# A change to a kernel

A Trainium2 kernel in raw Bass. Each change is traced through the code before it is run; then its result is given, and at the end why.

## The inputs

From the reference program:

~~~python
kernel_name = 'mk_conv_attn_hybrid_d4_conv_nchw96_051e06'
~~~

The reference program's inputs, by name, type and shape:

~~~text
x: float32 [4, 96, 56, 56]
L0_conv_pos_w: float32 [96, 1, 3, 3]
L0_conv_pos_b: float32 [96]
L0_conv_n1_w: float32 [96]
L0_conv_n1_b: float32 [96]
L0_conv_qkv_w: float32 [288, 96]
L0_conv_qkv_b: float32 [288]
L0_conv_lepe_w: float32 [96, 1, 5, 5]
L0_conv_lepe_b: float32 [96]
L0_conv_op_w: float32 [96, 96]
L0_conv_op_b: float32 [96]
L0_conv_n2_w: float32 [96]
L0_conv_n2_b: float32 [96]
L0_conv_fc1_w: float32 [384, 96]
L0_conv_fc1_b: float32 [384]
L0_conv_fc2_w: float32 [96, 384]
L0_conv_fc2_b: float32 [96]
L1_conv_W_in: float32 [96, 384]
L1_conv_b_in: float32 [384]
L1_conv_w_dw: float32 [192, 1, 3, 3]
L1_conv_b_dw: float32 [192]
L1_conv_A_log: float32 [768, 16]
L1_conv_Dp: float32 [768]
L1_conv_W_x: float32 [768, 38]
L1_conv_W_delta: float32 [6, 768]
L1_conv_b_delta: float32 [768]
L1_conv_ln_g: float32 [192]
L1_conv_ln_b: float32 [192]
L1_conv_W_out: float32 [192, 96]
L2_attn_Wqkv: float32 [96, 288]
L2_attn_bqkv: float32 [288]
L2_attn_Wff: float32 [96, 96]
L2_attn_bff: float32 [96]
L2_ffn_W1: float32 [384, 96]
L2_ffn_b1: float32 [384]
L2_ffn_W2: float32 [96, 384]
L2_ffn_b2: float32 [96]
L3_attn_Wqkv: float32 [96, 288]
L3_attn_bqkv: float32 [288]
L3_attn_Wff: float32 [96, 96]
L3_attn_bff: float32 [96]
L3_ffn_W1: float32 [384, 96]
L3_ffn_b1: float32 [384]
L3_ffn_W2: float32 [96, 384]
L3_ffn_b2: float32 [96]
~~~

## The kernel

This version passes the check below. Parts that the changes do not touch are left out, as marked.

~~~python
from contextlib import ExitStack
import concourse.bass as bass
from concourse import mybir
F32 = mybir.dt.float32
F16 = mybir.dt.float16
BF16 = mybir.dt.bfloat16
F8 = mybir.dt.float8e5
ALU = mybir.AluOpType
ACT = mybir.ActivationFunctionType
AXX = mybir.AxisListType.X
B, C, HW = 4, 96, 56
L = HW * HW
CH = 8 * HW
NCH = L // CH
HALVES = ((0, 4), (4, NCH))
HEADS, HD = 3, 32
NEG = -1.0e30
D2, D4, NS, DR = 192, 768, 16, 6
KT = D4 // 128
G = 4
NG = NS // G
STEPS = KT * NG
PAD = 6
PW = HW + 2 * PAD - 2
QW = 60
# ... lines 26 to 33 stand in the diff
    ("fc1_wT", 96, 384), ("fc1_b", 128, 3), ("fc2_wT", 128, 288), ("fc2_b", 96, 1),
    ("W_in", 96, 384), ("b_inA", 128, 2), ("b_inB", 64, 2), ("dwA", 128, 9), ("dwB", 64, 9),
    ("b_dwA", 128, 1), ("b_dwB", 64, 1), ("A_log", 128, 96), ("Dp", 128, 6), ("W_x", 128, 6 * 38),
    ("W_delta", 38, 768), ("b_delta", 128, 6), ("lnA", 128, 2), ("lnB", 64, 2), ("W_outA", 128, 96), ("W_outB", 64, 96),
]
for _l in ("2", "3"):
    PACK += [("WqT" + _l, 96, 97), ("Wk" + _l, 97, 96), ("Wv" + _l, 97, 96), ("Wff" + _l, 96, 96), ("bff" + _l, 96, 1),
             ("b1" + _l, 128, 3), ("b2" + _l, 96, 1)]
FFN_COLS = 384 + 288
AT, _at = {}, 0
# ... lines 44 to 47 left out
def hybrid_kernel(nc, x, packed, ffn_packed, onehot, masks1, masks2, out, upto=9):
    xf = x.rearrange("b c h w -> c b (h w)")
    of = out.rearrange("b c h w -> c b (h w)")
    x_save = nc.dram_tensor("x_save", (C, L), F32, kind="Internal").ap()
    xg_save = nc.dram_tensor("xg_save", (C, L), F32, kind="Internal").ap()
    top = ExitStack()
    def sem(name):
        return top.enter_context(nc.semaphore(name))
    names = set()
    def sbuf(stack, name, shape, dt=F32):
        while name in names:
            name += "_again"
        names.add(name)
        return stack.enter_context(nc.sbuf_tensor(name, shape, dt))
    with top:
        WP = sbuf(top, "WP", [128, PACKED])
        OH = sbuf(top, "OH", [96, 32 * 128], BF16)
# ... lines 65 to 77 left out
        PS = top.enter_context(nc.psum_tensor("PS", [128, 8, 512], F32))
        def w(name, a=0, b=None):
            p, at, m = AT[name]
            return WP[0:p, at + a:at + (m if b is None else b)]
        def banks(parts, half, rows=None):
            c0, c1 = HALVES[half]
            return PS[0:parts, c0:c1, 0:CH]
        def cols(t, half, parts=None):
            c0, c1 = HALVES[half]
            ap = t[:, c0 * CH:c1 * CH] if parts is None else t[0:parts, c0 * CH:c1 * CH]
            return ap.rearrange("p (c n) -> p c n", n=CH)
        def rows(t3, half, r0, q0):
            c0, c1 = HALVES[half]
            return t3[:, r0 + 8 * c0:r0 + 8 * c1, q0:q0 + HW]
        own = {e: sem("own_" + e) for e in ("act", "dve", "pool")}
        def chain(eng, name):
            count = [0]
            def link(ins):
                count[0] += 1
                ins.then_inc(own[name], 1)
                eng.wait_ge(own[name], count[0])
# ... lines 99 to 107 left out
        with nc.Block() as block:
# ... lines 109 to 114 left out
            def _(pe):
# ... lines 116 to 118 left out
                for j in range(3):
                    mm = pe.matmul(PS[0:128, 3 + j, 0:1], w("fc1_wT", 128 * j, 128 * j + 128), w("n2_b"),
                                   start=True, stop=True)
                mm.then_inc(prep_mm, 1)
# ... lines 123 to 127 left out
            def _(dve):
                link = chain(dve, "dve")
                dve.wait_ge(loaded, 48)
                link(dve.tensor_copy(identb[:, :], w("ident")))
                link(dve.tensor_scalar(qkvW[:, :], w("qkv_wT"), w("n1_w"), None, ALU.mult))
                link(dve.tensor_scalar(fc1W[:, :], w("fc1_wT"), w("n2_w"), None, ALU.mult))
                link(dve.tensor_tensor(Dsum[:, :], w("Dp", 0, 3), w("Dp", 3, 6), ALU.add))
                for i, l in enumerate("23"):
# ... lines 136 to 145 left out
                link(dve.tensor_scalar(qkvW[:, 96:192], qkvW[:, 96:192], HD ** -0.5, None, ALU.mult))
                link(dve.tensor_scalar(qkvB[:, 1:2], qkvB[:, 1:2], HD ** -0.5, None, ALU.mult))
                dve.wait_ge(prep_done, 1)
                link(dve.tensor_scalar(Aneg[:, :], Aneg[:, :], -1.0, None, ALU.mult))
        setup.close()
        last_sems = [loaded, prep_mm, prep_done, own["dve"], own["act"], own["pool"]]
        with nc.Block() as block:
            @block.sync
            def _(sp):
                clears(sp, last_sems)
        x_ready = sem("x_ready")
        mm = sem("matmuls")
        act_ev = sem("act_evacuated")
        dve_ev = sem("dve_evacuated")
# ... lines 160 to 166 stand in the diff
                def _(sp):
                    clears(sp, sems)
        def wave(pe, terms, waits=((), ()), out_parts=96, static=False):
            for half, (c0, c1) in enumerate(HALVES):
                for s, v in waits[half]:
                    pe.wait_ge(s, v)
                def one(c):
                    pairs = terms(c)
                    for i, (lhsT, rhs) in enumerate(pairs):
                        ins = pe.matmul(PS[0:out_parts, c, 0:CH] if isinstance(c, int) else
                                        PS[0:out_parts, bass.ds(c, 1), 0:CH].rearrange("p a n -> p (a n)"),
                                        lhsT, rhs, start=(i == 0), stop=(i == len(pairs) - 1))
                    ins.then_inc(mm, 1)
                if static:
                    for c in range(c0, c1):
                        one(c)
                else:
                    with pe.Fori(c0, c1) as c:
                        one(c)
        def chunk(t, parts):
            return lambda c: t[0:parts, bass.ds(c * CH, CH)]
        def split_rows(ap):
            return ap.rearrange("p (c r) w -> p c r w", r=8)
# ... lines 190 to 219 stand in the diff
                XP = sbuf(tmp, "XP", [C, 58 * 58])
# ... lines 221 to 227 stand in the diff
                def _(sp):
                    sp.wait_ge(ready, 1)
                    src = x.rearrange("b c h w -> c b h w")[:, bass.ds(b, 1), :, :].rearrange("c b h w -> c (b h) w")
                    sp.dma_start(XP3[:, 1:57, 1:57], src).then_inc(landed, 16)
                @block.gpsimd
                def _(pool):
                    pool.memset(XP[:, :], 0.0).then_inc(ready, 1)
                    for tap in range(9):
                        pool.tensor_scalar(posD[:, tap, :], w("ident", 0, 96)[0:96, :], w("pos_w", tap, tap + 1), None,
                                           ALU.mult).then_inc(ready, 1)
                    for t in (Q, Kp, Vp, V1):
                        pool.memset(t[:, :], 0.0).then_inc(ready, 1)
                    pool.wait_ge(landed, 16)
                    for h in range(2):
                        pool.wait_ge(act_ev, 1 + h)
                        o = rows(X[:, :].rearrange("c (h w) -> c h w", w=HW), h, 0, 0)
                        pool.tensor_tensor(o, o, rows(XP3, h, 1, 1), ALU.add).then_inc(x_ready, 1)
                @block.tensor
                def _(pe):
                    pe.wait_ge(ready, 10)
# ... lines 248 to 254 stand in the diff
                         [[(act_ev, 7 + h)] for h in range(2)])
                    wave(pe, lambda c: [(qkvW[:, 192:288], XM[:, bass.ds(c * CH, CH)])],
                         [[(dve_ev, 5 + h)] for h in range(2)])
                @block.scalar
                def _(act):
                    for h in range(2):
                        act.wait_ge(mm, HALVES[h][1])
                        nc.scalar.activation(cols(X, h), banks(96, h), ACT.Identity, bias=w("pos_b")).then_inc(act_ev, 1)
                    ln_act(act, 1, XM, SQ, SD, "eps6", 0)
                    act.wait_ge(ready, 14)
                    for h in range(2):
                        act.wait_ge(mm, 21 + HALVES[h][1])
                        nc.scalar.activation(split_rows(rows(Q3, h, 0, 0)), bank_rows(96, h), ACT.Identity,
                                             bias=qkvB[:, 0:1]).then_inc(act_ev, 1)
                    for h in range(2):
                        act.wait_ge(mm, 35 + HALVES[h][1])
                        nc.scalar.activation(split_rows(rows(Vp3, h, PAD, PAD)), bank_rows(96, h), ACT.Identity,
                                             bias=qkvB[:, 2:3]).then_inc(act_ev, 1)
                @block.vector
                def _(dve):
                    link = chain(dve, "dve")
                    ln_dve(dve, link, 1, XM, SD, XM, 2, 0)
                    dve.wait_ge(ready, 14)
                    for h in range(2):
                        dve.wait_ge(mm, 28 + HALVES[h][1])
                        dve.tensor_scalar(split_rows(rows(Kp3, h, PAD, PAD)), bank_rows(96, h), qkvB[:, 1:2], None,
                                          ALU.add).then_inc(dve_ev, 1)
# ... lines 282 to 296 left out
        def attention(which, Q, Kp, Vp, V1, RES):
            NI, NJ = (7, 4) if which == 1 else (6, 6)
            NQ = 112 if which == 1 else 100
# ... lines 300 to 318 left out
            with ExitStack() as tmp:
# ... lines 320 to 322 left out
                VR = [sbuf(tmp, f"VR{n}", [C, NK]) for n in range(2)]
                VT = [sbuf(tmp, f"VT{n}", [100, NP, C]) for n in range(2)]
                Pr = sbuf(tmp, "Pr", [NQ, HEADS, NK])
                PT = sbuf(tmp, "PT", [100, HEADS, NP * NQ])
# ... lines 327 to 329 left out
                ON = sbuf(tmp, "ON", [NQ, C])
# ... lines 331 to 338 left out
                def _(pool):
                    def part(i, j):
                        t = i * NJ + j
                        pool.wait_ge(v_turned, t + 1)
                        if which == 1:
                            pool.tensor_copy(QT[j % 2][:, :].rearrange("c (h w) -> c h w", w=14),
                                             Q3[:, bass.ds(i * 8, 8), 14 * j:14 * j + 14]).then_inc(gathered, 1)
                            pool.tensor_copy(KTt[j % 2][:, :].rearrange("c (h w) -> c h w", w=20),
                                             Kp3[:, bass.ds(i * 8 + 3, 14), 14 * j + 3:14 * j + 23]).then_inc(gathered, 1)
                            pool.tensor_copy(VR[j % 2][:, :].rearrange("c (h w) -> c h w", w=20),
                                             Vp3[:, bass.ds(i * 8 + 3, 14), 14 * j + 3:14 * j + 23]).then_inc(gathered, 1)
# ... lines 350 to 357 left out
                def _(pe):
                    pe.wait_ge(mask_in, 16)
                    def scores(i, j):
# ... lines 361 to 369 left out
                        for n, k in enumerate(KC):
                            ins = pe.transpose(PS[0:k, 3, 96 * n:96 * n + 96], VR[j % 2][:, 100 * n:100 * n + k],
                                               w("ident")[0:96, 0:96])
                        ins.then_inc(v_turned, 1)
                    def turn(i, j):
                        t = i * NJ + j
                        pe.wait_ge(p_kept, t + 1)
                        for h in range(HEADS):
                            pe.wait_ge(exped, 3 * t + h + 4)
                            for n, k in enumerate(KC):
                                ins = pe.transpose(PS[0:k, 4 + h, NQ * n:NQ * n + NQ], Pr[:, h, 100 * n:100 * n + k],
                                                   w("ident")[0:NQ, 0:NQ])
                        ins.then_inc(p_turned, 1)
                    def turn_out(i, j):
                        pe.wait_ge(normed, i * NJ + j + 1)
                        pe.transpose(PS[0:96, 7, 128:128 + NQ], ON[:, :], w("ident")[0:NQ, 0:NQ]).then_inc(o_turned, 1)
                    def mix(i, j):
# ... lines 387 to 390 left out
                        for h in range(HEADS):
                            for n, k in enumerate(KC):
                                ins = pe.matmul(PS[0:NQ, 7, 32 * h:32 * h + 32], PT[0:k, h, NQ * n:NQ * n + NQ],
                                                VT[j % 2][0:k, n, 32 * h:32 * h + 32],
                                                start=(n == 0), stop=(n == NP - 1))
                        ins.then_inc(mixed, 1)
# ... lines 397 to 408 left out
                def _(act):
                    nc.scalar.preload_act_table(ACT.Exp)
                    with act.Fori(0, NI) as i:
                        for j in range(NJ):
                            t = i * NJ + j
                            act.wait_ge(p_turned, t + 1)
                            for h in range(HEADS):
                                act.wait_ge(maxed, 3 * t + h + 1)
                                nc.scalar.activation(Pr[:, h, :], PS[0:NQ, h, 0:NK], ACT.Exp,
                                                     bias=nmx[:, j % 2, h:h + 1],
# ... lines 419 to 421 left out
                            for k, n0, n1 in PIECES:
                                ins = nc.scalar.activation(PT[0:k, :, NQ * n0:NQ * n1], PS[0:k, 4:7, NQ * n0:NQ * n1],
                                                           ACT.Copy)
                            ins.then_inc(p_kept, 1)
                @block.vector
                def _(dve):
                    def take(i, j):
# ... lines 429 to 435 left out
                        for k, n0, n1 in PIECES:
                            ins = dve.tensor_copy(VT[j % 2][0:k, n0:n1, :].rearrange("p n c -> p (n c)"),
                                                  PS[0:k, 3, 96 * n0:96 * n1])
                        ins.then_inc(v_kept, 1)
                    def norm(i, j):
                        t = i * NJ + j
                        dve.wait_ge(exped, 3 * t + 6)
                        dve.reciprocal(rinv[:, j % 2, :], rsum[:, j % 2, :]).then_inc(own["dve"], 1)
                        dve.wait_ge(own["dve"], t + 1)
                        dve.wait_ge(mixed, t + 3)
                        for h in range(HEADS):
                            ins = dve.tensor_scalar(ON[:, 32 * h:32 * h + 32], PS[0:NQ, 7, 32 * h:32 * h + 32],
                                                    rinv[:, j % 2, h:h + 1], None, ALU.mult)
                        ins.then_inc(normed, 1)
                    def write(i, j):
                        dve.wait_ge(o_turned, i * NJ + j + 1)
                        if which == 1:
                            dst = V13[:, bass.ds(i * 8, 8), 14 * j:14 * j + 14]
# ... lines 454 to 458 left out
                    def body(i, first, last):
                        for j in range(NJ):
                            if not (first and j == 0):
                                write(*before(i, j))
                            if not (last and j == NJ - 1):
                                take(*after(i, j))
                            norm(i, j)
                    take(0, 0)
                    peeled(dve, body)
                    write(NI - 1, NJ - 1)
        def l0_tail(X, Q, Kp, Vp, Vp3, V1, RES3):
# ... lines 470 to 476 stand in the diff
                    for tap in range(25):
                        pool.tensor_scalar(lepeD[:, tap, :], w("ident", 0, 96)[0:96, :], w("lepe_w", tap, tap + 1), None,
                                           ALU.mult).then_inc(ready, 1)
                    for h in range(2):
                        pool.wait_ge(act_ev, 1 + h)
                        o = rows(RL.rearrange("c (h w) -> c h w", w=HW), h, 0, 0)
                        pool.tensor_tensor(o, o, rows(RES3, h, 0, 0), ALU.add).then_inc(x_ready, 1)
                @block.tensor
                def _(pe):
                    pe.wait_ge(ready, 25)
                    wave(pe, lambda c: [(lepeD[:, 5 * dy + dx, :],
# ... lines 488 to 494 stand in the diff
                    wave(pe, lambda c: [(w("fc2_wT", 96 * j, 96 * j + 96), HB[:, j, bass.ds(c * CH, CH)])
                                        for j in range(3)], [[(act_ev, 11 + h)] for h in range(2)])
                @block.scalar
                def _(act):
                    for h in range(2):
                        act.wait_ge(mm, HALVES[h][1])
                        nc.scalar.activation(cols(RL, h), banks(96, h), ACT.Identity, bias=w("lepe_b")).then_inc(act_ev, 1)
                    ln_act(act, 2, XM, SQ, SD, "eps6", 2)
                    for j in range(3):
                        for h in range(2):
                            act.wait_ge(mm, 28 + 7 * j + HALVES[h][1])
                            nc.scalar.activation(cols(HB[:, j, :], h), banks(128, h), ACT.Gelu,
                                                 bias=fc1B[:, j:j + 1]).then_inc(act_ev, 1)
                @block.vector
                def _(dve):
                    link = chain(dve, "dve")
                    for h in range(2):
                        dve.wait_ge(mm, 7 + HALVES[h][1])
                        dve.scalar_tensor_tensor(out=cols(X, h), in0=banks(96, h), scalar=w("op_b"), in1=cols(X, h),
                                                 op0=ALU.add, op1=ALU.add).then_inc(dve_ev, 1)
                    ln_dve(dve, link, 2, XM, SD, XM, 2, 2)
                    for h in range(2):
                        dve.wait_ge(mm, 49 + HALVES[h][1])
                        dve.scalar_tensor_tensor(out=cols(X, h), in0=banks(96, h), scalar=w("fc2_b"), in1=cols(X, h),
                                                 op0=ALU.add, op1=ALU.add).then_inc(dve_ev, 1)
        gn_sum = sem("gn_sum")
        gn_mean = sem("gn_mean")
        def l1_front(X, U, YF):
            with ExitStack() as tmp:
                XG = sbuf(tmp, "XG", [C, L])
                SC1 = sbuf(tmp, "SC1", [C, L])
# ... lines 526 to 533 left out
                def _(pool):
                    pool.memset(PA[:, :], 0.0).then_inc(ready, 1)
                    pool.memset(PB[:, :], 0.0).then_inc(ready, 1)
                    for tap in range(9):
                        pool.tensor_scalar(DA[:, tap, :], w("ident"), w("dwA", tap, tap + 1), None,
                                           ALU.mult).then_inc(ready, 1)
                        pool.tensor_scalar(DB[:, tap, :], w("ident")[0:64, :], w("dwB", tap, tap + 1), None,
                                           ALU.mult).then_inc(ready, 1)
                @block.sync
                def _(sp):
                    sp.dma_start(X[:, :], x_save).then_inc(landed, 16)
                    sp.wait_ge(x_ready, 1)
                    sp.dma_start(xg_save, XG[:, :]).then_inc(stored, 16)
                    sp.wait_ge(act_ev, 6)
                    sp.dma_start(U[64:128, 1, :], U[0:64, 0, :]).then_inc(landed, 16)
                    sp.dma_start(U[0:64, 2, :], U[64:128, 0, :]).then_inc(landed, 16)
                    sp.dma_start(U[64:128, 2, :], U[0:64, 1, :]).then_inc(landed, 16)
                    sp.wait_ge(landed, 64)
                    sp.wait_ge(stored, 16)
                @block.scalar
                def _(act):
                    link = chain(act, "act")
                    act.wait_ge(landed, 16)
                    nc.scalar.activation(SC1[:, :], X[:, :], ACT.Copy, accum_out=st[:, 0:1]).then_inc(gn_sum, 1)
# ... lines 558 to 565 left out
                    act.wait_ge(ready, 20)
                    for h in range(2):
                        act.wait_ge(mm, HALVES[h][1])
                        nc.scalar.activation(split_rows(rows(PA3, h, 1, 1)), bank_rows(128, h), ACT.Identity,
                                             bias=w("b_inA", 0, 1)).then_inc(act_ev, 1)
                    for h in range(2):
                        act.wait_ge(mm, 14 + HALVES[h][1])
                        nc.scalar.activation(cols(U[:, 0, :], h), banks(128, h), ACT.Silu,
                                             bias=w("b_dwA")).then_inc(act_ev, 1)
                    for h in range(2):
                        act.wait_ge(mm, 21 + HALVES[h][1])
                        nc.scalar.activation(cols(U[0:64, 1, :], h), banks(64, h), ACT.Silu,
                                             bias=w("b_dwB")).then_inc(act_ev, 1)
                @block.tensor
                def _(pe):
                    pe.wait_ge(gn_sum, 1)
                    pe.matmul(PS[0:96, 7, 0:1], w("group"), st[:, 0:1], start=True, stop=True).then_inc(gn_mean, 1)
                    pe.wait_ge(gn_sum, 2)
                    pe.matmul(PS[0:96, 7, 8:9], w("group"), st[:, 2:3], start=True, stop=True).then_inc(gn_mean, 1)
                    pe.wait_ge(x_ready, 1)
# ... lines 586 to 595 left out
                def _(dve):
# ... lines 597 to 599 left out
                    dve.wait_ge(own["act"], 2)
                    dve.tensor_scalar(XG[:, :], XG[:, :], st[:, 4:5], None, ALU.mult).then_inc(x_ready, 1)
                    dve.wait_ge(ready, 20)
                    for h in range(2):
                        dve.wait_ge(mm, 7 + HALVES[h][1])
                        dve.tensor_scalar(split_rows(rows(PB3, h, 1, 1)), bank_rows(64, h), w("b_inB", 0, 1), None,
                                          ALU.add).then_inc(dve_ev, 1)
# ... lines 607 to 609 left out
                    dve.wait_ge(landed, 64)
                    for k in (1, 2):
                        link(dve.tensor_scalar(YF[:, k, :], U[:, k, :], Dsum[:, k:k + 1], None, ALU.mult))
        SW = 7 * HW
# ... lines 614 to 635 left out
        def scan(U, YF):
            with ExitStack() as tmp:
# ... lines 638 to 641 left out
                DL = [sbuf(tmp, f"DL{n}", [128, SW]) for n in range(2)]
# ... lines 643 to 673 left out
                def _(pe):
                    def project(c):
# ... lines 676 to 678 left out
                        for k in range(3):
                            ins = pe.matmul(PS[0:38, 0, 0:SW][:, ::-1], w("W_x", 38 * (k + 3), 38 * (k + 4)),
                                            back(U, k, c), start=False, stop=(k == 2))
                        ins.then_inc(xd_mm, 1)
# ... lines 683 to 690 left out
                    def replicate(c, what, g):
                        for half in range(2):
                            q = ORDER.index((what, g)) * 2 + half
                            pe.wait_ge(rep_kept, 16 * c + q + 1)
                            for j in range(2):
                                r = 16 * what + G * g + 2 * half + j
                                ins = pe.matmul(PS[0:128, 1 + 2 * half + j, 0:SW], OH[:, 128 * r:128 * r + 128],
                                                SPL[:, :], start=True, stop=True)
                            ins.then_inc(rep_mm, 1)
# ... lines 700 to 702 left out
                    def body(c, first, last):
                        for k in range(KT):
                            for g in range(NG):
# ... lines 706 to 728 left out
                                for j in range(G):
                                    ins = pe.matmul(PS[0:128, 6 + k % 2, 0:SW], w("ident"), Ab[st % 3][:, j, :],
                                                    start=(g == 0 and j == 0), stop=(g == NG - 1 and j == G - 1))
                                ins.then_inc(summed, 1)
                    everywhere(pe, body)
                @block.scalar
                def _(act):
# ... lines 736 to 743 left out
                    def softplus(k, idx, own0):
                        bias = w("b_delta", k, k + 1)
# ... lines 746 to 748 left out
                        nc.scalar.activation(T1[:, :], PS[0:128, 5, 0:SW], ACT.Abs, bias=bias).then_inc(own["act"], 1)
                        nc.scalar.activation(T2[:, :], PS[0:128, 5, 0:SW], ACT.Relu, bias=bias).then_inc(dl_read, 1)
                        act.wait_ge(own["act"], own0 + 1)
                        nc.scalar.activation(T1[:, :], T1[:, :], ACT.Exp, scale=-1.0).then_inc(own["act"], 1)
                        act.wait_ge(own["act"], own0 + 2)
                        nc.scalar.activation(T1[:, :], T1[:, :], ACT.Ln, bias=1.0).then_inc(soft, 1)
# ... lines 755 to 770 left out
                    def decays(k, g, c):
# ... lines 772 to 775 left out
                        for j in range(G):
                            col = k * NS + g * G + j
                            ins = nc.scalar.activation(Ab[st % 3][:, j, :], DL[k % 2][:, :], ACT.Exp,
                                                       scale=Aneg[:, col:col + 1])
                        ins.then_inc(a_up, 1)
# ... lines 781 to 843 left out
                def _(dve):
                    dve.memset(hc[:, :], 0.0).then_inc(own["dve"], 1)
                    dve.wait_ge(own["dve"], 1)
# ... lines 847 to 854 left out
                    def body(c, first, last):
                        for k in range(KT):
                            for g in range(NG):
# ... lines 858 to 860 left out
                                if not first:
# ... lines 862 to 864 left out
                                for j in range(G):
                                    col = k * NS + g * G + j
                                    ins = dve.tensor_tensor_scan(bb[:, j, :], aa[:, j, :], bb[:, j, :],
                                                                 hc[:, col:col + 1], ALU.mult, ALU.add)
                                ins.then_inc(scanned, 1)
# ... lines 870 to 872 left out
                                dve.tensor_tensor(aa[:, :, :], bb[:, :, :], CR[:, G * g:G * g + G, :], ALU.mult)\
# ... lines 874 to 878 left out
                                if g == 1 and k == 0 and not first:
                                    add_y(KT - 1, c - 1, STEPS * c + 3)
                        if last:
                            add_y(KT - 1, c, STEPS * c + STEPS + 3)
                    everywhere(dve, body)
        def l1_tail(X, YF):
            with ExitStack() as tmp:
                XG = sbuf(tmp, "XG2", [C, L])
                YA = sbuf(tmp, "YA", [128, L])
# ... lines 888 to 894 stand in the diff
                    sp.dma_start(X[:, :], x_save).then_inc(landed, 16)
                    sp.dma_start(XG[:, :], xg_save).then_inc(landed, 16)
                @block.tensor
                def _(pe):
                    wave(pe, lambda c: [(w("selA", 128 * k, 128 * k + 128), YF[:, k, bass.ds(c * CH, CH)])
# ... lines 900 to 925 stand in the diff
                            nc.scalar.activation(cols(t, h), banks(p, h), ACT.Silu, bias=w(bias, 1, 2)).then_inc(act_ev, 1)
                @block.vector
                def _(dve):
                    link = chain(dve, "dve")
                    for n, (t, p) in enumerate(((YA, 128), (YB, 64))):
# ... lines 931 to 942 stand in the diff
                        link(dve.tensor_tensor(cols(YA, h), cols(YA, h), cols(SA, h), ALU.mult))
                        dve.tensor_tensor(cols(YB, h), cols(YB, h), cols(SB_, h), ALU.mult).then_inc(dve_ev, 1)
                    dve.wait_ge(landed, 32)
                    for h in range(2):
                        dve.wait_ge(mm, 35 + HALVES[h][1])
                        dve.tensor_tensor(cols(X, h), banks(96, h), cols(X, h), ALU.add).then_inc(dve_ev, 1)
        chain_mm = sem("chain_mm")
        chain_kept = sem("chain_kept")
        xt_mm = sem("xt_mm")
        xt_kept = sem("xt_kept")
        def linear_attention(X, l):
            n = "23"[l]
            with ExitStack() as tmp:
# ... lines 956 to 962 stand in the diff
                KV = sbuf(tmp, "KV", [96, 96])
                R = sbuf(tmp, "R", [96, 96])
                Pm = sbuf(tmp, "Pm", [97, 96])
                block = tmp.enter_context(nc.Block())
                def piece(t, tile):
                    return t[:, tile // 5, 97 * (tile % 5):97 * (tile % 5) + 97]
                @block.gpsimd
                def _(pool):
# ... lines 971 to 977 stand in the diff
                    for t in range(NT):
                        ins = pe.transpose(piece(PS[0:TT, 0:6, 0:485], t), XN[:, t * TT:(t + 1) * TT],
                                           w("ident")[0:97, 0:97])
                    ins.then_inc(xt_mm, 1)
                    pe.wait_ge(xt_kept, 2)
                    for t in range(NT):
                        ins = pe.matmul(PS[0:97, 7, 0:97], piece(XT[:, :, :], t), piece(XT[:, :, :], t),
                                        start=(t == 0), stop=(t == NT - 1))
                    ins.then_inc(chain_mm, 1)
                    small = ((Gs[:, :], w("Wk" + n), 97), (w("Wv" + n), T1[:, :], 96), (KV[:, :], w("Wff" + n), 96),
                             (w("WqT" + n), R[:, :], 97))
                    for i, (lhsT, rhs, p) in enumerate(small):
# ... lines 990 to 993 left out
                    wave(pe, lambda c: [(Pm[:, :], XN[:, bass.ds(c * CH, CH)])])
                @block.scalar
                def _(act):
                    ln_act(act, 0, XM, SQ, SD, "eps5", 0)
# ... lines 998 to 1001 left out
                def _(dve):
                    link = chain(dve, "dve")
                    ln_dve(dve, link, 0, XM, SD, XN, 0, 0)
# ... lines 1005 to 1009 left out
                    dve.tensor_tensor(KV[:, :], PS[0:96, 6, 128:224], w("blockdiag"), ALU.mult).then_inc(chain_kept, 1)
                    dve.wait_ge(chain_mm, 4)
                    dve.tensor_copy(R[:, :], PS[0:96, 6, 256:352]).then_inc(chain_kept, 1)
                    dve.wait_ge(chain_mm, 5)
                    dve.tensor_copy(Pm[:, :], PS[0:97, 6, 384:480]).then_inc(chain_kept, 1)
                    for h in range(2):
                        dve.wait_ge(mm, 14 + HALVES[h][1])
                        dve.scalar_tensor_tensor(out=cols(X, h), in0=banks(96, h), scalar=w("bff" + n), in1=cols(X, h),
                                                 op0=ALU.add, op1=ALU.add).then_inc(dve_ev, 1)
        def quantised_ffn(X, l):
            with ExitStack() as tmp:
# ... lines 1021 to 1027 stand in the diff
                def half16(h, p=128):
# ... lines 1029 to 1035 stand in the diff
                    wave(pe, lambda c: [(w2q[:, l, 96 * j:96 * j + 96], H8[:, j, c * CH:(c + 1) * CH])
                                        for j in range(3)],
                         [[(act_ev, 9 + h), (dve_ev, 9 + h)] for h in range(2)], static=True)
                @block.scalar
                def _(act):
                    ln_act(act, 0, XM, SQ, SD, "eps5", 0)
                    for j in range(4):
                        p = 128 if j < 3 else 96
                        for h in range(2):
                            act.wait_ge(mm, 14 + 7 * j + HALVES[h][1])
                            if j:
                                act.wait_ge(dve_ev, 5 + 2 * (j - 1) + h)
                            nc.scalar.activation(half16(h, p).rearrange("p (c n) -> p c n", n=CH), banks(p, h),
                                                 ACT.Copy).then_inc(act_ev, 1)
                @block.vector
                def _(dve):
                    link = chain(dve, "dve")
                    ln_dve(dve, link, 0, XM, SD, XQ, 0, 0, fp8=True)
                    for j in range(3):
                        for h in range(2):
                            c0, c1 = HALVES[h]
                            dve.wait_ge(act_ev, 5 + 2 * j + h)
                            link(dve.tensor_scalar(half16(h), half16(h), b1q[:, l, j:j + 1], None, ALU.add))
                            dve.tensor_scalar(H8[:, j, c0 * CH:c1 * CH], half16(h), 0.0, None, ALU.max,
                                              saturate=False).then_inc(dve_ev, 1)
                    for h in range(2):
                        dve.wait_ge(act_ev, 11 + h)
                        link(dve.tensor_scalar(half16(h, 96), half16(h, 96), b2q[:, l:l + 1], None, ALU.add))
                        c0, c1 = HALVES[h]
                        link(dve.tensor_tensor(X[:, c0 * CH:c1 * CH], X[:, c0 * CH:c1 * CH], half16(h, 96), ALU.add))
        def save(X, b=None):
            dst = x_save if b is None else of[:, bass.ds(b, 1), :].rearrange("c b n -> c (b n)")
            with nc.Block() as block:
                @block.sync
                def _(sp):
                    sp.dma_start(dst, X[:, :]).then_inc(stored, 16)
                    sp.wait_ge(stored, 16)
            finish([stored])
        with nc.Fori(0, B) as b:
            with ExitStack() as l0:
                X = sbuf(l0, "X", [C, L])
                with ExitStack() as at:
                    Q = sbuf(at, "Q", [C, QW * QW])
                    Kp = sbuf(at, "Kp", [C, PW * PW])
                    Vp = sbuf(at, "Vp", [C, PW * PW])
                    V1 = sbuf(at, "V1", [C, QW * QW])
# ... lines 1082 to 1090 left out
                    if upto >= 3:
                        l0_tail(X, Q, Kp, Vp, Vp3, V1, RES3)
                        finish(SMALL)
                save(X)
            if upto >= 4:
                with ExitStack() as l1:
                    YF = sbuf(l1, "YF", [128, 3, L])
                    with ExitStack() as u:
                        U = sbuf(u, "U", [128, 3, L])
                        with ExitStack() as xs:
                            XF = sbuf(xs, "XF", [C, L])
                            l1_front(XF, U, YF)
                            finish(SMALL + [gn_sum, gn_mean])
                        scan(U, YF)
                        finish(SCAN + [own["pool"]])
                    X = sbuf(l1, "X2", [C, L])
                    l1_tail(X, YF)
                    finish(SMALL)
                    save(X)
            with ExitStack() as l2:
                X = sbuf(l2, "X3", [C, L])
                with nc.Block() as block:
                    @block.sync
                    def _(sp):
                        sp.dma_start(X[:, :], x_save).then_inc(landed, 16)
                        sp.wait_ge(landed, 16)
                finish([landed])
                if upto >= 6:
                    for l in range(2):
                        linear_attention(X, l)
                        finish(SMALL + [chain_mm, chain_kept, xt_mm, xt_kept])
                        quantised_ffn(X, l)
                        finish(SMALL)
# ... lines 1124 to 1130 stand in the diff
    h = np.arange(96) // 16
    k["blockdiag"] = (h[:, None] == h[None]) * 0.25
    rows_of = np.arange(384) % 192
    sel = (rows_of[:, None] == np.arange(192)[None]) - 1 / 192
    sel = sel.reshape(3, 128, 192).transpose(1, 0, 2)
    k["selA"] = sel[:, :, :128].reshape(128, 384)
    k["selB"] = sel[:, :, 128:].reshape(128, 192)
    k["eps6"] = np.full((128, 1), 1e-6)
    k["eps5"] = np.full((128, 1), 1e-5)
    onehot = np.zeros((96, 32, 128), np.float32)
# ... lines 1141 to 1144 left out
    m1 = np.full((112, 28, 280), NEG, np.float32)
# ... lines 1146 to 1152 left out
    m2 = np.full((100, 36, 100), NEG, np.float32)
# ... lines 1154 to 1160 left out
    def upper(m):
        return (m.reshape(len(m), -1).view(np.uint32) >> 16).astype(np.uint16)
    return k, upper(onehot), upper(m1), upper(m2)
def pack_weights(a, k):
# ... lines 1165 to 1171 left out
    p.update(pos_w=c["pos_w"].reshape(96, 9), lepe_w=c["lepe_w"].reshape(96, 25), qkv_wT=c["qkv_w"].T,
             qkv_b=c["qkv_b"].reshape(3, 96).T, op_wT=c["op_w"].T, fc1_wT=c["fc1_w"].T,
             fc1_b=c["fc1_b"].reshape(3, 128).T, fc2_wT=tiles(c["fc2_w"].T, 3))
# ... lines 1175 to 1183 left out
    p.update(W_in=m["W_in"], b_inA=b_in[:128], b_inB=b_in[128:], dwA=dw[:128], dwB=dw[128:],
             b_dwA=col(m["b_dw"])[:128], b_dwB=col(m["b_dw"])[128:], A_log=tiles(m["A_log"], 6), Dp=tiles(col(m["Dp"]), 6),
             W_x=tiles(wx, 6), W_delta=wd, b_delta=tiles(col(m["b_delta"]), 6), lnA=ln[:128], lnB=ln[128:],
             W_outA=m["W_out"][:128], W_outB=m["W_out"][128:])
    for l in "23":
        wq, wk, wv = [np.concatenate([a[f"L{l}_attn_Wqkv"][:, 96 * i:96 * i + 96],
# ... lines 1190 to 1218 left out
~~~

## The check

Each version is built for the chip and then run in the instruction-level simulator with its race detector on. The run must end, and the outputs must be finite and agree with the reference within bounds. A version can fail by a data race, a semaphore race, a deadlock, NaN or inf, wrong values, a read of memory that it has not written, or a refusal by the build. The simulator fills memory that was never written with NaN and refuses most reads of bytes that still belong to an earlier tile. The race detector takes semaphore waits and drains, with what follows from them, as order. Queue order serves between TensorE's matmuls and transposes, except in the row-tile case below; on another engine it does not order a compute instruction's write after an earlier compute instruction's read, whatever the distance. It also counts as data races, when nothing orders them, two engines on one PSUM bank and 32-partition quadrant, reads included; two matmuls from different row tiles of one tiling mode into one bank and quadrant; and two Pool instructions in which different Q7 cores both read or both write the same 16 partitions, the cores being counted from each operand's start partition. A wait on an engine's compute instruction covers its earlier compute instructions. Most reads of SBUF or PSUM bytes last written under another tensor's name are refused, padding included.

## Change 1, to the kernel above

~~~diff
--- before.py
+++ after.py
@@ -26,8 +26,8 @@
 TT = 112
 NT = L // TT
 PACK = [
-    ("ident", 128, 128), ("centre", 96, 96), ("mean96", 96, 96), ("group", 96, 96),
-    ("selA", 128, 384), ("selB", 128, 192), ("mean192", 128, 128), ("blockdiag", 96, 96),
+    ("ident", 128, 128), ("centre", 96, 96), ("pick96", 96, 13), ("pick192", 128, 13), ("group", 96, 96),
+    ("selA", 128, 384), ("selB", 128, 192), ("blockdiag", 96, 96),
     ("eps6", 128, 1), ("eps5", 128, 1),
     ("pos_w", 96, 9), ("pos_b", 96, 1), ("n1_w", 96, 1), ("n1_b", 96, 1), ("lepe_w", 96, 25), ("lepe_b", 96, 1),
     ("qkv_wT", 96, 288), ("qkv_b", 96, 3), ("op_wT", 96, 96), ("op_b", 96, 1), ("n2_w", 96, 1), ("n2_b", 96, 1),
@@ -160,7 +160,9 @@
         landed = sem("landed")
         stored = sem("stored")
         ready = sem("pool_ready")
-        SMALL = [x_ready, mm, act_ev, dve_ev, landed, stored, ready, own["act"], own["dve"], own["pool"]]
+        var_mm = sem("var_mm")
+        inverted = sem("inverted")
+        SMALL = [x_ready, var_mm, inverted, mm, act_ev, dve_ev, landed, stored, ready, own["act"], own["dve"], own["pool"]]
         def finish(sems):
             with nc.Block() as block:
                 @block.sync
@@ -190,30 +192,45 @@
         def bank_rows(parts, half):
             c0, c1 = HALVES[half]
             return PS[0:parts, c0:c1, 0:CH].rearrange("p c (r w) -> p c r w", w=HW)
-        def ln_pe(pe, X, SQ, act0, dve0, first):
+        def spread(pe, SD, parts, waits):
+            pe.wait_ge(inverted, 1)
+            for h, (c0, c1) in enumerate(HALVES):
+                for sm, v in waits[h]:
+                    pe.wait_ge(sm, v)
+                for c in range(c0, c1):
+                    pe.matmul(PS[0:parts, c, 0:CH], w("ident", c, c + 1)[0:NCH, :].broadcast_to((NCH, parts)), SD[:, :],
+                              start=True, stop=True).then_inc(mm, 1)
+        def ln_pe(pe, X, SQ, SD, act0, dve0, first):
             wave(pe, lambda c: [(w("centre"), X[0:96, bass.ds(c * CH, CH)])], first)
-            wave(pe, lambda c: [(w("mean96"), SQ[0:96, bass.ds(c * CH, CH)])],
-                 [[(act_ev, act0 + h + 1), (dve_ev, dve0 + h + 1)] for h in range(2)])
+            for c in range(NCH):
+                if c in (0, HALVES[1][0]):
+                    pe.wait_ge(act_ev, act0 + (1 if c == 0 else 2))
+                ins = pe.matmul(PS[0:NCH, 7, 0:CH], w("pick96", 6 - c, 13 - c), SQ[0:96, c * CH:(c + 1) * CH],
+                                start=(c == 0), stop=(c == NCH - 1))
+            ins.then_inc(var_mm, 1)
+            spread(pe, SD, 96, [[(dve_ev, dve0 + h + 1)] for h in range(2)])
+        def deviation(act, SD, eps):
+            act.wait_ge(var_mm, 1)
+            nc.scalar.activation(SD[:, :], PS[0:NCH, 7, 0:CH], ACT.Sqrt, bias=w(eps)[0:NCH, :]).then_inc(act_ev, 2)
         def ln_act(act, wv, XM, SQ, SD, eps, dve0):
             for h in range(2):
                 act.wait_ge(dve_ev, dve0 + 1 + h)
                 nc.scalar.activation(cols(SQ, h, 96), cols(XM, h, 96), ACT.Square).then_inc(act_ev, 1)
-            for h in range(2):
-                act.wait_ge(mm, 7 * (wv + 1) + HALVES[h][1])
-                nc.scalar.activation(cols(SD, h, 96), banks(96, h), ACT.Sqrt, bias=w(eps)[0:96, :]).then_inc(act_ev, 1)
+            deviation(act, SD, eps)
         def ln_dve(dve, link, wv, XM, SD, out_t, act0, dve0, fp8=False):
             for h in range(2):
                 dve.wait_ge(mm, 7 * wv + HALVES[h][1])
                 dve.tensor_copy(cols(XM, h, 96), banks(96, h)).then_inc(dve_ev, 1)
+            dve.wait_ge(act_ev, act0 + 4)
+            dve.reciprocal(SD[:, :], SD[:, :]).then_inc(inverted, 1)
             for h in range(2):
-                dve.wait_ge(act_ev, act0 + 3 + h)
-                link(dve.reciprocal(cols(SD, h, 96), cols(SD, h, 96)))
+                dve.wait_ge(mm, 7 * (wv + 1) + HALVES[h][1])
                 dve.wait_ge(dve_ev, dve0 + 1 + h)
                 if fp8:
-                    dve.tensor_tensor(cols(out_t, h, 96), cols(XM, h, 96), cols(SD, h, 96), ALU.mult,
+                    dve.tensor_tensor(cols(out_t, h, 96), cols(XM, h, 96), banks(96, h), ALU.mult,
                                       saturate=False).then_inc(dve_ev, 1)
                 else:
-                    dve.tensor_tensor(cols(out_t, h, 96), cols(XM, h, 96), cols(SD, h, 96),
+                    dve.tensor_tensor(cols(out_t, h, 96), cols(XM, h, 96), banks(96, h),
                                       ALU.mult).then_inc(dve_ev, 1)
         def front(b, X, Q, Kp, Vp, V1, Q3, Kp3, Vp3):
             with ExitStack() as tmp:
@@ -221,7 +238,7 @@
                 posD = sbuf(tmp, "posD", [C, 9, C])
                 XM = sbuf(tmp, "XM0", [C, L])
                 SQ = sbuf(tmp, "SQ0", [C, L])
-                SD = sbuf(tmp, "SD0", [C, L])
+                SD = sbuf(tmp, "SD0", [NCH, CH])
                 XP3 = XP[:, :].rearrange("c (h w) -> c h w", w=58)
                 block = tmp.enter_context(nc.Block())
                 @block.sync
@@ -248,7 +265,7 @@
                     pe.wait_ge(landed, 16)
                     wave(pe, lambda c: [(posD[:, 3 * dy + dx, :], XP3[:, bass.ds(c * 8 + dy, 8), dx:dx + HW])
                                         for dy in range(3) for dx in range(3)])
-                    ln_pe(pe, X, SQ, 2, 0, [[(x_ready, 1)], [(x_ready, 2)]])
+                    ln_pe(pe, X, SQ, SD, 2, 0, [[(x_ready, 1)], [(x_ready, 2)]])
                     wave(pe, lambda c: [(qkvW[:, 0:96], XM[:, bass.ds(c * CH, CH)])],
                          [[(act_ev, 5 + h), (dve_ev, 3 + h)] for h in range(2)])
                     wave(pe, lambda c: [(qkvW[:, 96:192], XM[:, bass.ds(c * CH, CH)])],
@@ -470,7 +487,7 @@
             with ExitStack() as tmp:
                 lepeD = sbuf(tmp, "lepeD", [C, 25, C])
                 HB = sbuf(tmp, "HB", [128, 3, L])
-                RL, XM, SQ, SD = Q[:, 0:L], Kp[:, 0:L], V1[:, 0:L], Vp[:, 0:L]
+                RL, XM, SQ, SD = Q[:, 0:L], Kp[:, 0:L], V1[:, 0:L], Vp[0:NCH, 0:CH]
                 block = tmp.enter_context(nc.Block())
                 @block.gpsimd
                 def _(pool):
@@ -488,7 +505,7 @@
                                          Vp3[:, bass.ds(c * 8 + PAD - 2 + dy, 8), PAD - 2 + dx:PAD - 2 + dx + HW])
                                         for dy in range(5) for dx in range(5)])
                     wave(pe, lambda c: [(w("op_wT"), RL[:, bass.ds(c * CH, CH)])], [[(x_ready, 1)], [(x_ready, 2)]])
-                    ln_pe(pe, X, SQ, 2, 2, [[(dve_ev, 1)], [(dve_ev, 2)]])
+                    ln_pe(pe, X, SQ, SD, 2, 2, [[(dve_ev, 1)], [(dve_ev, 2)]])
                     for j in range(3):
                         wave(pe, lambda c: [(fc1W[:, 128 * j:128 * j + 128], XM[:, bass.ds(c * CH, CH)])],
                              [[(act_ev, 5 + 2 * j + h)] + [(dve_ev, 5 + h)] * (j == 0) for h in range(2)], 128)
@@ -888,7 +905,7 @@
                 YB = sbuf(tmp, "YB", [64, L])
                 SA = sbuf(tmp, "SA", [128, L])
                 SB_ = sbuf(tmp, "SB_", [64, L])
-                SD = sbuf(tmp, "SD1", [128, L])
+                SD = sbuf(tmp, "SD1", [NCH, CH])
                 block = tmp.enter_context(nc.Block())
                 @block.sync
                 def _(sp):
@@ -900,26 +917,29 @@
                                         for k in range(3)], out_parts=128)
                     wave(pe, lambda c: [(w("selB", 64 * k, 64 * k + 64), YF[:, k, bass.ds(c * CH, CH)])
                                         for k in range(3)], [[(act_ev, 1 + h), (dve_ev, 1 + h)] for h in range(2)], 64)
-                    wave(pe, lambda c: [(w("mean192"), SA[:, bass.ds(c * CH, CH)]),
-                                        (w("mean192")[0:64, :], SB_[:, bass.ds(c * CH, CH)])],
-                         [[(act_ev, 3 + h), (dve_ev, 3 + h)] for h in range(2)], 128)
+                    pe.wait_ge(act_ev, 4)
+                    for c in range(NCH):
+                        for n, (t, p) in enumerate(((SA, 128), (SB_, 64))):
+                            ins = pe.matmul(PS[0:NCH, 7, 0:CH], w("pick192", 6 - c, 13 - c)[0:p, :],
+                                            t[:, c * CH:(c + 1) * CH], start=(c == 0 and n == 0),
+                                            stop=(c == NCH - 1 and n == 1))
+                    ins.then_inc(var_mm, 1)
+                    spread(pe, SD, 128, [[(dve_ev, 3 + h)] for h in range(2)])
                     pe.wait_ge(landed, 32)
                     wave(pe, lambda c: [(w("W_in", 192, 320), XG[:, bass.ds(c * CH, CH)])],
-                         [[(act_ev, 5 + h)] for h in range(2)], 128)
+                         [[(dve_ev, 6)], [(dve_ev, 8)]], 128)
                     wave(pe, lambda c: [(w("W_in", 320, 384), XG[:, bass.ds(c * CH, CH)])],
                          [[(act_ev, 7 + h)] for h in range(2)], 64)
                     wave(pe, lambda c: [(w("W_outA"), YA[:, bass.ds(c * CH, CH)]),
                                         (w("W_outB"), YB[:, bass.ds(c * CH, CH)])],
-                         [[(act_ev, 9 + h), (dve_ev, 5 + h)] for h in range(2)])
+                         [[(act_ev, 9 + h), (dve_ev, 9 + h)] for h in range(2)])
                 @block.scalar
                 def _(act):
                     for n, (t, y) in enumerate(((SA, YA), (SB_, YB))):
                         for h in range(2):
                             act.wait_ge(dve_ev, 2 * n + 1 + h)
                             nc.scalar.activation(cols(t, h), cols(y, h), ACT.Square).then_inc(act_ev, 1)
-                    for h in range(2):
-                        act.wait_ge(mm, 14 + HALVES[h][1])
-                        nc.scalar.activation(cols(SD, h), banks(128, h), ACT.Sqrt, bias=w("eps5")).then_inc(act_ev, 1)
+                    deviation(act, SD, "eps5")
                     for n, (t, p, bias) in enumerate(((SA, 128, "b_inA"), (SB_, 64, "b_inB"))):
                         for h in range(2):
                             act.wait_ge(mm, 21 + 7 * n + HALVES[h][1])
@@ -931,12 +951,16 @@
                         for h in range(2):
                             dve.wait_ge(mm, 7 * n + HALVES[h][1])
                             dve.tensor_copy(cols(t, h), banks(p, h)).then_inc(dve_ev, 1)
-                    for h in range(2):
-                        dve.wait_ge(act_ev, 5 + h)
-                        dve.wait_ge(dve_ev, 3 + h)
-                        link(dve.reciprocal(cols(SD, h), cols(SD, h)))
-                        for t, p, g in ((YA, 128, "lnA"), (YB, 64, "lnB")):
-                            link(dve.tensor_tensor(cols(t, h), cols(t, h), cols(SD, h, p), ALU.mult))
+                    dve.wait_ge(act_ev, 6)
+                    dve.reciprocal(SD[:, :], SD[:, :]).then_inc(inverted, 1)
+                    dve.wait_ge(dve_ev, 4)
+                    for h in range(2):
+                        dve.wait_ge(mm, 14 + HALVES[h][1])
+                        for t, p in ((YA, 128), (YB, 64)):
+                            dve.tensor_tensor(cols(t, h), cols(t, h), banks(p, h), ALU.mult).then_inc(dve_ev, 1)
+                    for h in range(2):
+                        dve.wait_ge(dve_ev, 8)
+                        for t, g in ((YA, "lnA"), (YB, "lnB")):
                             link(dve.tensor_scalar(cols(t, h), cols(t, h), w(g, 0, 1), w(g, 1, 2), ALU.mult, ALU.add))
                     for h in range(2):
                         dve.wait_ge(act_ev, 9 + h)
@@ -956,7 +980,7 @@
                 XN = sbuf(tmp, "XN", [97, L])
                 XM = sbuf(tmp, "XM2", [C, L])
                 SQ = sbuf(tmp, "SQ2", [C, L])
-                SD = sbuf(tmp, "SD2", [C, L])
+                SD = sbuf(tmp, "SD2", [NCH, CH])
                 XT = sbuf(tmp, "XT", [TT, 6, 485])
                 Gs = sbuf(tmp, "Gs", [97, 97])
                 T1 = sbuf(tmp, "T1a", [97, 96])
@@ -971,7 +995,7 @@
                     pool.memset(XN[96:97, :], 1.0).then_inc(ready, 1)
                 @block.tensor
                 def _(pe):
-                    ln_pe(pe, X, SQ, 0, 0, ((), ()))
+                    ln_pe(pe, X, SQ, SD, 0, 0, ((), ()))
                     pe.wait_ge(dve_ev, 4)
                     pe.wait_ge(act_ev, 4)
                     pe.wait_ge(ready, 1)
@@ -1021,7 +1045,7 @@
                 XQ = sbuf(tmp, "XQ", [C, L], F8)
                 XM = sbuf(tmp, "XM3", [C, L])
                 SQ = sbuf(tmp, "SQ3", [C, L])
-                SD = sbuf(tmp, "SD3", [C, L])
+                SD = sbuf(tmp, "SD3", [NCH, CH])
                 Y16 = sbuf(tmp, "Y16", [128, 2, 4 * CH], F16)
                 H8 = sbuf(tmp, "H8", [128, 3, L], F8)
                 block = tmp.enter_context(nc.Block())
@@ -1029,7 +1053,7 @@
                     return Y16[0:p, h, 0:CH * (HALVES[h][1] - HALVES[h][0])]
                 @block.tensor
                 def _(pe):
-                    ln_pe(pe, X, SQ, 0, 0, ((), ()))
+                    ln_pe(pe, X, SQ, SD, 0, 0, ((), ()))
                     for j in range(3):
                         wave(pe, lambda c: [(w1q[:, l, 128 * j:128 * j + 128], XQ[:, c * CH:(c + 1) * CH])],
                              [[(act_ev, 3 + 2 * j + h)] + [(dve_ev, 3 + h)] * (j == 0) for h in range(2)], 128, static=True)
@@ -1124,7 +1148,9 @@
                 save(X, b)
 def shape_constants():
     import numpy as np
-    k = {"ident": np.eye(128), "mean96": np.full((96, 96), 1 / 96), "mean192": np.full((128, 128), 1 / 192)}
+    k = {"ident": np.eye(128)}
+    for n, parts in ((96, 96), (192, 128)):
+        k[f"pick{n}"] = (np.arange(13) == 6) * np.full((parts, 1), 1 / n)
     k["centre"] = np.eye(96) - 1 / 96
     g = np.arange(96) // 3
     k["group"] = (g[:, None] == g[None]) / (3 * L)
~~~

### Trace

1. The hunks in order.
- PACK: `mean96` and `mean192` become `pick96` (96x13) and `pick192` (128x13).
- New semaphores `var_mm` and `inverted` join SMALL.
- `spread`, `ln_pe`, `deviation`, `ln_act` and `ln_dve`: the variance goes to PSUM bank 7, rows 0..6. SD becomes [7, 448], and its reciprocal is spread back into banks 0..6.
- `front`: SD0 is [NCH, CH] and the call gains SD.
- `l0_tail`: SD is `Vp[0:NCH, 0:CH]`.
- `l1_tail`: SD1 is small, with its own variance loop, spread, and new `dve_ev` numbers.
- `linear_attention` and `quantised_ffn`: SD2 and SD3 are small.
- `shape_constants`: the pick arrays.

2. Pick arithmetic. `(np.arange(13) == 6) * np.full((parts, 1), 1 / n)` has shape (parts, 13), matching PACK. `w("pick96", 6 - c, 13 - c)` takes seven columns. For c=0 these are columns 6..12 and the nonzero one is output row 0; for c=3, columns 3..9, row 3; for c=6, columns 0..6, row 6. The other rows receive zero. The group has start at c=0 and stop at c=6, so row c holds the mean of chunk c. For 192 channels, 14 matmuls run with one start, at c=0 and n=0. Slicing `[0:p, :]` to 64 rows matches SB_. The values are right.

3. Does bank 7 clash with anything? `HALVES` ends at NCH=7, so the waves use banks 0..6. In `linear_attention` the Gram matmul writes bank 7, but after `pe.wait_ge(act_ev, 4)`. ACT counts 1, 2 for the squares, then 4 from the Sqrt that reads bank 7. The read precedes the write. The reader takes only `PS[0:NCH, 7, 0:CH]`, exactly the written rows.

4. Spread operands. `w("ident", c, c + 1)[0:NCH, :]` is e_c over seven partitions, and its broadcast is a step-0 free dimension with partitions still in dim 0. Output is SD[c, n] on every output row. K=7 agrees between lhsT and SD, N=448 fits a bank, and all operands start at partition 0, so no second row position arises. The Trainium skill's SBUF page takes partitions from dim 0 and lets later dims have their own step; step 0 fits that form.

5. Semaphore trace for `front` (wv=1, act0=2, dve0=0). The position wave takes mm to 7 and centre to 14. DVE copies at mm 11 and 14, giving dve_ev 1 and 2. ACT squares take act_ev to 3 and 4. PE variance waits for 3 at c=0 and 4 at c=4, which are those squares. var_mm becomes 1, Sqrt takes act_ev to 6, DVE waits for 6, and the reciprocal sets inverted to 1. Spread takes mm to 21; DVE waits for 18 and 21. No cycle forms: each wait names a step already enabled.

6. Could the +2 open a wait early? The Q wave waits for act_ev 5 and 6, both met by Sqrt alone, and for dve_ev 3 and 4, the two multiplies that read the spread banks. Thus PE overwrites banks 0..3 only after their reader. Q evacuation takes act_ev to 7 and 8, as the K wave expects, at mm 25 and 28 as ACT waits. All `act_ev` increments come from ACT, so no other engine can meet them.

7. Spread overwrites centre's banks. Its per-half wait `(dve_ev, dve0 + h + 1)` is the copy out of those banks. While DVE multiplies banks 0..3, PE can be writing only 4..6. In-place XM: ACT's square reads are covered by `dve.wait_ge(act_ev, act0 + 4)`, and DVE's own copy by the `dve_ev` wait. The multiply has one PSUM input, which the Trainium skill's PSUM page permits; SD has PE as its last reader after `inverted`.

8. `l0_tail` (wv=2, act0=2, dve0=2). mm: lepe 7, op 14, centre 21, spread 28. DVE: X adds 1, 2, copies 3, 4, multiplies 5, 6. The fc1 wave waits for dve_ev 5 and 6, and Gelu for mm 32 onward. Does Sqrt into Vp overtake the lepe reads of Vp? ACT waits for var_mm, raised by a later matmul; matmuls complete in program order by the TensorE page, so the reads are done.

9. `quantised_ffn` and `linear_attention`: act_ev 1, 2, 4, dve_ev 1..4, mm 14 after spread. Later constants 14 + 7j, act_ev 5 + 2j and dve_ev 3 + h agree. Transposes into banks 0..5 wait for dve_ev 4. XN row 96 is still set by Pool.

10. `l1_tail`. Copies give dve_ev 1..4 and squares act_ev 1..4. Variance waits for all four. Sqrt gives 6; then reciprocal and spread take mm to 21. Multiplies raise dve_ev: half 0 gives 5, 6, half 1 gives 7, 8. W_in waits for 6 and 8, so each half's banks are free. Silu overwrites SA at mm 25, after PE's variance reads. The affine steps wait for 8 and are linked. The YB products raise 9 and 10, matching `(dve_ev, 9 + h)`; the YA product is linked before each. Silu gives act_ev 7..10 and W_out reaches mm 42; the final adds wait for 39 and 42.

11. Reset. Both new semaphores are in SMALL, which `finish(SMALL)` passes to `clears` after each printed layer-norm block. The `finish` after `front` lies in lines 1082 to 1090, which are left out. A stale 1 would otherwise matter, but mm and act_ev need the same clear there. SBUF use shrinks.

12. Residual build questions are the step-0 stationary operand and `.then_inc(act_ev, 2)`. The overview says compute semaphores increment by 1, yet nothing printed shows a refusal of 2. The riskiest new access is spread's rewrite of banks DVE has just copied; `for sm, v in waits[h]` closes it. The forecast is a pass, with small doubt over those operand forms.

Verdict before the run: it passes the check (chance of passing: 87 in 100).

### Result

The version passed the check.

## Why change 1 passed

A near version failed with a data race:

~~~text
RaceCondition: Single-core race (core 0)
READ(Q) without proper synchronization with prior op WRITE(Q) which is Pool instruction #239, but this READ is only synchronized with Pool instructions through #238.
Prior Instruction I-3300 :  PL TensorTensor wait:S[act_evacuated]>=1 out=[dt.float32@Q_set:[[3600, 96], [1, 1792]]] in=[dt.float32@Q_set:[[3600, 96], [1, 1792]], dt.float32@RES_set:[[3600, 96], [60, 32], [1, 56]]] op=AluOpType.add  update:S[x_ready]++1
[cut]
~~~

From that version to this one:

~~~diff
--- before.py
+++ after.py
@@ -163,5 +163,5 @@
         var_mm = sem("var_mm")
         inverted = sem("inverted")
-        SMALL = [var_mm, inverted, mm, act_ev, dve_ev, landed, stored, ready, own["act"], own["dve"], own["pool"]]
+        SMALL = [x_ready, var_mm, inverted, mm, act_ev, dve_ev, landed, stored, ready, own["act"], own["dve"], own["pool"]]
         def finish(sems):
             with nc.Block() as block:
~~~

The place most easily broken is the list that `finish(SMALL)` clears. `front` raises `x_ready` once per half, to 2, and `l0_tail` reuses it: Pool adds the residual into `RL` (a view of `Q`) with `.then_inc(x_ready, 1)`. The `op_wT` wave then reads `RL` after `[[(x_ready, 1)], [(x_ready, 2)]]`. If the count is still 2, both waits pass at once.

The near version dropped `x_ready` from `SMALL`, the only line that differs. Its message names the Pool TensorTensor that waits for `act_evacuated` >= 1, adds `RES_set` into 1792 columns of `Q_set` and increments `x_ready`. That is the half 0 add of `l0_tail`. The unsynchronised reader is not named; likely it is the `op_wT` matmul. The clear between `front` and `l0_tail` lies in left-out lines, but the near run fits its going through this list.

The deciding rule comes from the code and the message: a wait whose value is counted from zero orders a read only if the count starts at zero. In this version `SMALL` holds `x_ready`, `var_mm` and `inverted`. The rewritten banks are held by `spread`'s `dve_ev` waits, and the later waves by the multiplies' `dve_ev` counts.

The trace in hindsight. The forecast was right. Steps 5 to 10 decided it, by recounting `act_ev`, `dve_ev` and `mm` in each block, and the recount agrees. Step 11 checked only the two new names in `SMALL` and did not ask whether the older `x_ready` survived the rewrite of that line; step 8 did not trace the `op_wT` wave's waits on it. Step 11 also rested on a left-out `finish` after `front`. The pass settles the doubts of step 12 for the build and simulator: the step-0 stationary operand and `.then_inc(act_ev, 2)` were accepted. It settles nothing about the chip.

To carry over. When a change rewrites a list of semaphores to clear between blocks, compare old and new lists name by name, and for each name find the later block whose waits need it to start from zero.
